# A change to a kernel

A Trainium2 kernel in raw Bass. Each change is traced through the code before it is run; then its result is given, and at the end why.

## The inputs

From the reference program:

~~~python
kernel_name = 'mk_decoder_postln_d1_seqx_r8_2ddfc9'
~~~

The reference program's inputs, by name, type and shape:

~~~text
x: float32 [16, 128, 256]
ctx_2048: float32 [16, 128, 256]
mask_Bx1xSxS_fk0: float32 [16, 1, 128, 128]
L0_attn_Wqkv: float32 [768, 256]
L0_attn_bqkv: float32 [768]
L0_attn_Wo: float32 [256, 256]
L0_attn_bo: float32 [256]
L0_xattn_Wq: float32 [256, 256]
L0_xattn_Wk: float32 [256, 256]
L0_xattn_Wv: float32 [256, 256]
L0_xattn_Wo: float32 [256, 256]
L0_xattn_gate: float32 [1, 32, 1, 1]
L0_ffn_wq: float32 [256, 2048]
L0_ffn_bq: float32 [2048]
L0_ffn_wk: float32 [256, 2048]
L0_ffn_bk: float32 [2048]
L0_ffn_wv: float32 [256, 2048]
L0_ffn_bv: float32 [2048]
L0_ffn_wo: float32 [2048, 256]
L0_ffn_bo: float32 [256]
L0_ffn_ln1_w: float32 [256]
L0_ffn_ln1_b: float32 [256]
L0_ffn_ln2_w: float32 [256]
L0_ffn_ln2_b: float32 [256]
L0_ffn_w_gate: float32 [256, 4]
L0_ffn_we1: float32 [4, 256, 256]
L0_ffn_be1: float32 [4, 256]
L0_ffn_we2: float32 [4, 256, 256]
L0_ffn_be2: float32 [4, 256]
~~~

## The kernel

This version passes the check below. Parts that the changes do not touch are left out, as marked.

~~~python
from contextlib import ExitStack
import numpy as np
import concourse.bass as bass
from concourse import mybir
F32 = mybir.dt.float32
F32R = mybir.dt.float32r
BF16 = mybir.dt.bfloat16
ALU = mybir.AluOpType
ACT = mybir.ActivationFunctionType
AX = mybir.AxisListType
EPS = 1e-5
FMAX = 3.4028234663852886e38
NB, S, D = 16, 128, 256
class Queue:
    def __init__(self, engine, sems):
        self.engine, self.sems, self.reached = engine, sems, {}
    def wait_ge(self, name, value):
        if self.reached.get(name, 0) < value:
            self.reached[name] = value
            self.engine.wait_ge(self.sems(name), value)
# ... lines 21 to 27 left out
def program(nc, I, out):
    ctx = ExitStack()
    sem = Sems(nc, ctx)
    def sb(name, shape, dt=F32, st=ctx):
        return st.enter_context(nc.sbuf_tensor(name, shape, dt))
    bank = [ctx.enter_context(nc.psum_tensor(f"bank{k}", [128, 512], F32)) for k in range(8)]
    X = sb("X", [128, NB, D])
    ident = sb("ident", [128, 128])
# ... lines 36 to 48 left out
    VPOOL = sb("vpool", [128, 256, 32], F32, st_ab)
    XTh = [sb(f"XTh{i}", [128, 2, 256], F32R, st_ab) for i in range(2)]
    XTl = [sb(f"XTl{i}", [128, 2, 256], F32R, st_ab) for i in range(2)]
# ... lines 52 to 57 left out
    OTf = sb("OTf", [128, 512], F32, st_ab)
    R, OS = OTf[:, 0:256], OTf[:, 256:512]
    rr = sb("rr", [128, 16], F32, st_ab)
    ON = sb("ON", [128, 256], F32, st_ab)
    OTh = sb("OTh", [128, 256], F32R, st_ab)
    OTl = sb("OTl", [128, 256], F32R, st_ab)
    Wh = [sb(f"{L}_Wh", [128, 2, 1024], F32R, st_ab) for L in "AB"]
    Wl = [sb(f"{L}_Wl", [128, 2, 1024], F32R, st_ab) for L in "AB"]
# ... lines 66 to 71 left out
    nmT = [[sb(f"A_nmT{i}", [48, 1, 128], BF16, st_ab) for i in range(2)],
           [sb(f"B_nmT{i}", [96, 2, 128], BF16, st_ab) for i in range(2)]]
    bcol = sb("A_bcol", [128, 6], F32, st_ab)
    tabsB = sb("B_tabs", [128, 3, 128], F32, st_ab)
    CX = sb("B_CX", [128, 2, 256], F32, st_ab)
    MK = [sb(f"B_MK{i}", [128, 2, 128], F32, st_ab) for i in range(2)]
    MT = [sb(f"B_MT{i}", [128, 2, 128], F32, st_ab) for i in range(2)]
# ... lines 79 to 83 left out
    QS = [[STK[:, 32 * i:32 * i + 16, :] for i in range(10)], [STK[:, 64 * j:64 * j + 32, :] for j in JB]]
    KS = [[STK[:, 32 * i + 16:32 * i + 32, :] for i in range(10)], [STK[:, 64 * j + 32:64 * j + 48, :] for j in JB]]
    AS = [STK[:, 64 * j + 48:64 * j + 64, :] for j in JB]
    VPA = [VPOOL[:, 16 * i:16 * i + 16, :] for i in range(10)]
# ... lines 88 to 91 left out
    ND, NH, NI, W, U, NK = (16, 8), (16, 32), (2, 4), (16, 8), (4, 16), (1, 2)
    RW = ({"q": 48, "k": 48}, {"q": 30, "k": 24, "a": 24})
    DR = [{k: [nc.dram_tensor(f"{'AB'[L]}dr{k}{i}", [2, RW[L][k] * NH[L] * 128], BF16, kind="Internal").ap()
               for i in range(2)] for k in RW[L]} for L in range(2)]
    DS = [[nc.dram_tensor(f"{'AB'[L]}ds{i}", [NK[L], 3 * NH[L], 128], BF16, kind="Internal").ap() for i in range(2)]
# ... lines 97 to 99 left out
    NA, NN = 64, 320
    def unit(n):
        L = int(n >= NA)
# ... lines 103 to 112 left out
    def v_xt(c, n):
        return c + 1 if c < 8 else 8 + 2 * (c - 8) + (1 if n else 2)
    def k_proj(c, ti):
        return 2 * c + ti if c < 8 else 16 + 3 * (c - 8) + ti
    def k_val(c, n, b):
        return 2 * c + b if c < 8 else 16 + 4 * (c - 8) + (0, 2, 1, 3)[2 * n + b]
# ... lines 119 to 134 left out
    def n_v(og, k):
        return 2 * (og - 16) + k
    def ones_sem(L, b):
        return ("ones_A", 160) if not L else (f"ones_B{b % 5}", 64)
    def step0(c):
        return 8 * c if c < 8 else NA + 32 * (c - 8)
    def pass2_unit(s):
        return s - 12 if s - 12 < NA and s >= 12 else s - 26 if s - 26 >= NA and s - 26 < NN else None
# ... lines 143 to 175 stand in the diff
            return e.matmul(o, ll, rh, start=False, stop=stop)
# ... lines 177 to 183 stand in the diff
                q.wait_ge("x_dve", 2 * cc + 2)
            else:
                q.wait_ge(f"ld_x{cc}", 16)
# ... lines 187 to 225 stand in the diff
            i3 = b % len(QS[L])
            if n % U[L] == 0:
# ... lines 228 to 233 left out
            if not L:
                q.wait_ge("identb", 1)
                e.matmul(bank[n % 2][:, :].rearrange("p (a b) -> p a b", a=4), causalTb[:, :],
                         identb[:, :].unsqueeze(1).to_broadcast([128, 4, 128]), start=True, stop=False, skip_group_check=True)
            for j, h in enumerate(hs):
                m = e.matmul(bank[n % 2][:, j * 128:j * 128 + 128], QS[L][i3][0:rows, h, :], (AS if kd else KS[L])[i3][0:rows, h % 16, :],
                             start=bool(L), stop=bool(L) or j == 3, skip_group_check=not L)
# ... lines 241 to 254 stand in the diff
            i3 = b % len(QS[L])
            kb = 2 + n % 2
            if n >= 2:
                m_ = n - 2
                if m_ >= NA and unit(m_)[2] == 0:
# ... lines 260 to 271 left out
        def pv(n):
            L, b, kd, t, i, hs = unit(n)
            g = b + 16 * L
            og = out_group(g, kd)
            first, last = (t, i) == (0, 0), (t, i) == (1, NI[L] - 1)
            c = g // 2
            q.wait_ge("e_act", n + 1)
            if first:
# ... lines 280 to 290 stand in the diff
            if first:
                q.wait_ge("ones", 1 + NI[1])
            vp = VPB[kd][b % 4]
            for den in range(2):
                for j, h in enumerate(hs):
                    lw = ones[:, i, :] if den else vp[:, h, :]
                    cs = den * 256 + t * 128
                    m = e.matmul(bank[4 + og % 2][32 * j:32 * j + 32, cs:cs + 128], lw, PT[n % 3][:, j * 128:j * 128 + 128],
                                 start=first and den == 0, stop=last and den == 1, skip_group_check=True)
# ... lines 300 to 326 stand in the diff
                for ti in range(2):
                    project(c, ti)
# ... lines 329 to 362 stand in the diff
        k = base + ln % slots
        e.bn_stats(stat[:, k, :], src).then_inc(sem(f"{name}_bn"), 1)
        q.wait_ge(f"{name}_bn", 3 * ln + 1)
        e.bn_aggr(mv[:, k, :], stat[:, k, :]).then_inc(sem(f"{name}_bn"), 1)
        q.wait_ge(f"{name}_bn", 3 * ln + 2)
        e.tensor_scalar(ve[:, k:k + 1], mv[:, k, 1:2], EPS, None, ALU.add).then_inc(sem(f"{name}_bn"), 1)
    def layernorm_power(e, q, ln, name, base=0, slots=8):
        k = base + ln % slots
        q.wait_ge("mhalf", 1)
        q.wait_ge(f"{name}_bn", 3 * ln + 3)
        e.tensor_tensor(rstd[:, k:k + 1], ve[:, k:k + 1], mhalf[:, 0:1], ALU.pow).then_inc(sem(f"{name}_pow"), 1)
    def layernorm_apply(e, q, dst, src, ln, name, base=0, slots=8):
        k = base + ln % slots
        q.wait_ge(f"{name}_pow", ln + 1)
        return e.tensor_scalar(dst, src, mv[:, k, 0:1], rstd[:, k:k + 1], ALU.subtract, ALU.mult)
    def dve_ab(e, steps):
        q = Queue(e, sem)
        def split_weights(L):
            for n in range(2):
                ns = slice(n * 1024, n * 1024 + 1024)
                q.wait_ge("w_act", 2 * L + n + 1)
                e.tensor_tensor(Wl[L][:, :, :].rearrange("p a b -> p (a b)")[:, ns], (WstA, WstB)[L][n],
# ... lines 385 to 391 stand in the diff
            tabs, tc = (tabsB, 0) if L else (tabsA, 3 * ti)
            kr = 2 * c + ti
            v4 = lambda a: a.rearrange("p f (b s) -> p (f b) s", b=2)
            q.wait_ge(*tabs_ready[L])
            q.wait_ge("ab_act", 2 * k_proj(c, ti) + 2)
            if kr:
                q.wait_ge("rp_pool", 3 * kr)
            e.tensor_tensor(v4(tt[:, 2:4, :]), v4(ab[:, :, :]), tabs[:, tc, :].unsqueeze(1).to_broadcast([128, 4, 128]),
                            ALU.mult).then_inc(sem("rp_dve"), 1)
        def clamp(c):
            mkf = MK[c % 2][:, :, :].rearrange("p a b -> p (a b)")
            q.wait_ge(f"ld_mk{c % 2}", 16 * ((c - 8) // 2 + 1))
            e.tensor_scalar(mkf, mkf, -FMAX, None, ALU.max).then_inc(sem("clamp"), 1)
        def maxima(n):
# ... lines 406 to 413 left out
            q.wait_ge("clamp", b // 2 + 1)
            mk = MK[(b // 2) % 2][:, b % 2, :]
            for j in range(4):
                sl = bank[kb][:, j * 128:j * 128 + 128]
# ... lines 418 to 420 left out
        def shift(g):
# ... lines 422 to 442 left out
        def mask2(n):
            L, b, kd, t, i, hs = unit(n)
            v4 = lambda a: a.rearrange("p (a b) -> p a b", a=4)
            q.wait_ge("mt_act", b // 2 + 1)
            q.wait_ge("t_pe", n + 1)
            q.wait_ge("pv_pe", n - 2)
            e.tensor_tensor(v4(PT[n % 3][:, :]), v4(bank[2 + n % 2][:, :]),
                            MT[(b // 2) % 2][:, b % 2, :].unsqueeze(1).to_broadcast([128, 4, 128]), ALU.add).then_inc(sem("mt_dve"), 1)
        def recip(g, kd):
            og = out_group(g, kd)
            ob = 4 + og % 2
            q.wait_ge("pv_pe", last_unit(g, kd) + 1)
            if og > 16:
                q.wait_ge("n_dve", n_v(og, 0))
# ... lines 457 to 461 left out
        def normalise(g, kd):
            L = g // 16
            og = out_group(g, kd)
            ob = 4 + og % 2
            q.wait_ge("n_dve", n_v(og, 1))
            if kd:
# ... lines 468 to 472 left out
                for t in range(2):
                    sl = slice(t * 128, t * 128 + 128)
# ... lines 475 to 483 left out
        def divide(g):
            v3 = lambda a: a.rearrange("p (h x) -> p h x", h=16)
# ... lines 486 to 496 stand in the diff
            if g:
# ... lines 498 to 504 stand in the diff
            L, b = divmod(g, 16)
            q.wait_ge("wo_pe", g + 1)
            if not L:
# ... lines 508 to 514 stand in the diff
            layernorm_apply(e, q, X[:, g % 16, :], z[:, :], g, "ln").then_inc(sem("x_dve"), 1)
        if steps.start == 0:
            q.wait_ge("ld_c", 48)
            e.tensor_copy(identb[:, :], ident[:, :]).then_inc(sem("identb"), 1)
            e.memset(mhalf[:, :], -0.5).then_inc(sem("mhalf"), 1)
            split_weights(0)
            for c in range(2):
                x_low(c, 0)
# ... lines 523 to 539 stand in the diff
            if n2 is not None and n2 >= NA and unit(n2)[2] == 0:
# ... lines 541 to 562 stand in the diff
            q.wait_ge("ld_w" + "AB"[L], 32)
            for n in range(2):
                ns = slice(n * 1024, n * 1024 + 1024)
                e.activation(Wh[L][:, :, :].rearrange("p a b -> p (a b)")[:, ns], (WstA, WstB)[L][n], ACT.Copy).then_inc(sem("w_act"), 1)
        def x_high(c, n):
            q.wait_ge("xt_pe", v_xt(c, n))
            if c > 8 or (c and not n):
                if c < 8:
                    q.wait_ge("v_pe", 2 * c)
                elif c == 8:
# ... lines 573 to 579 stand in the diff
            q.wait_ge("pj_pe", kp + 1)
            if c > 8 and ti == 0:
                q.wait_ge("sp_pool", 2 * kp - 1)
            elif kp:
                kr = 2 * c + ti - 1 if ti < 2 else 2 * c + 1
                q.wait_ge("rp_pool", 3 * kr + 2)
                q.wait_ge("rp_dve", kr + 1)
# ... lines 587 to 593 stand in the diff
                    m = e.activation(ab[:, hf, :], src, ACT.Identity, bias=bcol[:, 2 * ti + hf:2 * ti + hf + 1])
                m.then_inc(sem("ab_act"), 1)
        def split(c, ti, part):
            kp = k_proj(c, ti)
            pb = PB[kp % 2]
            if part == 0:
                if ti < 2:
                    q.wait_ge("rp_pool", 3 * (2 * c + ti) + 3)
                else:
                    q.wait_ge("ab_act", 2 * kp + 2)
                if kp >= 2:
                    co, to = (c - 1, ti) if c < 8 else (c, 0) if ti == 2 else (c - 1, ti + 1) if c > 8 else (c - 1, ti)
                    q.wait_ge(*dw_sem(co, to))
                e.activation(pb[:, 0, :, :], (ab if ti == 2 else y)[:, :, :], ACT.Copy).then_inc(sem("sp_act"), 1)
            else:
                q.wait_ge("sp_pool", 2 * kp + 1)
                e.activation(pb[:, 1, :, :], y[:, :, :], ACT.Copy).then_inc(sem("sp_act"), 1)
        def masks(c):
# ... lines 612 to 618 stand in the diff
            q.wait_ge("v_pe", k_val(c, n, b) + 1)
            if not L:
# ... lines 621 to 627 stand in the diff
                q.wait_ge("z_B", 1 + 2 * ((g - 16) % 4) + n)
# ... lines 629 to 635 stand in the diff
        def shift(g):
            L = g // 16
            nk, nh = NK[L], NH[L]
# ... lines 639 to 645 stand in the diff
            if L and kd == 0:
                q.wait_ge("mt_dve", v_masked(n))
# ... lines 648 to 652 left out
                e.activation(PT[n % 3][:, :], bank[2 + n % 2][:, :], ACT.Exp).then_inc(sem("e_act"), 1)
        def out_of_bank(g):
# ... lines 655 to 661 stand in the diff
                q.wait_ge("ld_A", 48)
                if g:
# ... lines 664 to 670 stand in the diff
                q.wait_ge("wo_pe", g)
                e.activation(OTh[:, :], ON[:, :], ACT.Copy).then_inc(sem("oh_act"), 1)
        if steps.start == 0:
            split_weights(0)
            for c in range(2):
                x_high(c, 0)
                evacuate(c, 0)
                split(c, 0, 0)
                split(c, 0, 1)
                evacuate(c, 1)
                split(c, 1, 0)
                split(c, 1, 1)
# ... lines 683 to 722 stand in the diff
            L = c // 8
            tabs, tc = (tabsB, 0) if L else (tabsA, 3 * ti)
            kr = 2 * c + ti
            v3 = lambda a: a.rearrange("p (b s) -> p b s", b=2)
            q.wait_ge(*tabs_ready[L])
            q.wait_ge("ab_act", 2 * k_proj(c, ti) + 2)
# ... lines 729 to 739 left out
            e.tensor_tensor(y[:, :, :], tt[:, 2:4, :], tt[:, 0:2, :], ALU.add).then_inc(sem("rp_pool"), 1)
        def split(c, ti, part):
            kp = k_proj(c, ti)
            pb = PB[kp % 2]
            q.wait_ge("sp_act", 2 * kp + part + 1)
            if part == 0:
                if ti == 2:
                    q.wait_ge("sp_pool", 2 * kp)
                e.tensor_tensor(y[:, :, :], (ab if ti == 2 else y)[:, :, :], pb[:, 0, :, :], ALU.subtract).then_inc(sem("sp_pool"), 1)
            else:
                q.wait_ge("sp_pool", 2 * kp + 1)
                e.tensor_tensor(pb[:, 2, :, :], y[:, :, :], pb[:, 1, :, :], ALU.subtract).then_inc(sem("sp_pool"), 1)
        def init_stack(i):
            p = 2 * JB[i]
# ... lines 754 to 760 stand in the diff
                q.wait_ge("w_dve", 4)
            elif (b, n) == (3, 1):
                q.wait_ge("z_dve", 16)
# ... lines 764 to 769 left out
        def add_adapter(g):
            q.wait_ge("n_dve", n_v(out_group(g, 1), 2))
            e.tensor_tensor(ON[:, :], ON[:, :], OS[:, :], ALU.add).then_inc(sem("n_pool"), 1)
        def out_low(g):
            q.wait_ge("oh_act", g + 1)
            q.wait_ge("n_pool", g - 15)
            e.tensor_tensor(OTl[:, :], ON[:, :], OTh[:, :].bitcast(F32), ALU.subtract).then_inc(sem("ol_pool"), 1)
        def add_bias(g):
# ... lines 778 to 780 left out
            e.tensor_tensor(X[:, g, :], X[:, g, :], boA, ALU.add).then_inc(sem("xb_pool"), 1)
        if steps.start == 0:
            for i in range(10):
                e.memset(VPA[i], 0.0).then_inc(sem("z_A"), 1)
            q.wait_ge("z_A", 10)
            e.memset(VPOOL[:, 0:160, 16:17], 1.0).then_inc(sem("z_A"), 1)
            for c in range(2):
                for ti in range(2):
                    rope(c, ti)
# ... lines 790 to 797 stand in the diff
            if s in (46, 54, 62, 70, 78):
                init_stack((46, 54, 62, 70, 78).index(s))
# ... lines 800 to 815 left out
            if s - 1 in ends:
                add_bias(ends[s - 1])
            if s - 1 in norms:
                g, kd = norms[s - 1]
# ... lines 820 to 835 stand in the diff
            e.dma_start(dst, src).then_inc(sem(name), 16)
        def parts_out(c, ti):
            L = c // 8
            k = "qka"[ti]
            kp = k_proj(c, ti)
            q.wait_ge("sp_pool", 2 * kp + 2)
            wv = DR[L][k][c % 2][:, 0:3 * ND[L] * NH[L] * 128].rearrange("b (a p t) -> b p a t", a=6, p=128)
            for b in range(2):
                load(wv[b], PB[kp % 2][:, :, :, b * 128:b * 128 + 128].rearrange("p a f t -> p (a f) t"), dw_sem(c, ti)[0])
        def stack_in(c, ti, b):
            L = c // 8
            k = "qka"[ti]
            nd = ND[L]
# ... lines 849 to 859 left out
            T = {"q": QS[L], "k": KS[L], "a": AS}[k][i3]
            rows = DR[L][k][c % 2].rearrange("b (r c) -> b r c", c=NH[L] * 128)
            for hg in range(1 + L):
                row = 64 * hg
                slot = 16 * hg if k == "q" else 0
                for part, m, rep in ((0, 1, 3), (1, 1, 2), (2, 1, 1)) if k == "q" else ((0, 3, 1), (0, 2, 1), (0, 1, 1)):
                    more = RW[L][k] - 3 * nd if part == 2 else 0
                    sr = rows[b, part * nd:(part + m) * nd + more, hg * 2048:hg * 2048 + 2048]
                    n = sr.shape[0]
                    if rep > 1:
# ... lines 870 to 882 stand in the diff
                row = 64 * hg + 48 if L else 96
                load(QS[L][b % (5 if L else 10)][row:row + 3 * nk, 16 * hg:16 * hg + 16, :], dv[:, 16 * hg:16 * hg + 16, :], shift_sem(g)[0])
        def ones_rows(i):
            q.wait_ge("z_S", i + 1)
            for T, r in ((KS[1], 48), (AS, 51)):
                for g in (0, 64):
                    load(T[i][g + r:g + r + 3, :, :], ot[0:3, :], f"ones_B{i}")
        def load_ctx(c):
            if c > 8:
                q.wait_ge("xt_pe", v_xt(c - 1, 1))
            load(CX[:, :, :], I["ctx"].rearrange("b p d -> p b d")[:, 2 * c - 16:2 * c - 14, :], "ld_cx")
        def load_mask(c):
            if c >= 10:
                q.wait_ge("m_dve", last_unit(2 * (c - 2) + 1, 0) + 1)
                q.wait_ge("mt_pe", c - 9)
            load(MK[c % 2][:, :, :], I["mask"].rearrange("b o p k -> p (b o) k")[:, 2 * c - 16:2 * c - 14, :], f"ld_mk{c % 2}")
        if steps.start == 0:
# ... lines 900 to 916 left out
            for i in range(10):
                load(KS[0][i][96:99, :, :], ot[0:3, :], "ones_A")
            for c in range(2):
                for ti in range(2):
                    parts_out(c, ti)
                    for b in range(2):
                        stack_in(c, ti, b)
            load_ctx(8)
# ... lines 925 to 951 stand in the diff
    st_ab.close()
# ... lines 953 to 1052 left out
    def norm_dve(e, q, c, k):
        b = k % 4
        bi = 4 * (c % 4) + b
        if k < 4:
# ... lines 1057 to 1060 left out
            e.bn_stats(stat[:, b, :], X[:, bi, :]).then_inc(sem("cn_bn"), 1)
            q.wait_ge("cn_bn", 9 * c + 2 * b + 1)
            e.bn_aggr(mv[:, b, :], stat[:, b, :]).then_inc(sem("cn_bn"), 1)
            if k == 3:
                q.wait_ge("cn_bn", 9 * c + 8)
                e.tensor_scalar(ve[:, 0:4], mv[:, 0:4, 1], EPS, None, ALU.add).then_inc(sem("cn_bn"), 1)
        else:
# ... lines 1068 to 1072 left out
            e.tensor_scalar(XN[:, b, :], X[:, bi, :], mv[:, b, 0:1], rstd[:, b:b + 1], ALU.subtract, ALU.mult).then_inc(sem("xn_dve"), 1)
# ... lines 1074 to 1082 left out
    def xt_act(e, q, c, t, o):
# ... lines 1084 to 1098 left out
        e.activation(XF[i][:, t, :], o[:, :], ACT.Identity, scale=wc[:, t:t + 1], bias=wc[:, 2 + t:3 + t]).then_inc(sem("xf_act"), 1)
        q.wait_ge("xf_act", 2 * c + t + 1)
        e.activation(XCh[i][:, t, :], XF[i][:, t, :], ACT.Copy).then_inc(sem("xh_act"), 1)
# ... lines 1102 to 1105 left out
    def pe_c(e):
        q = Queue(e, sem)
        def project(v, kq):
# ... lines 1109 to 1113 left out
            for t in range(2):
                cs = slice(kq * 512 + t * 256 + hh * 128, kq * 512 + t * 256 + hh * 128 + 128)
# ... lines 1116 to 1119 left out
        def values(v):
            c, r = divmod(v, 16)
            hp, hf = divmod(r, 2)
            o = turn_bank(q, ("v", v))
            for b in range(2):
                xs = slice((2 * hf + b) * 128, (2 * hf + b) * 128 + 128)
                for t in range(2):
                    cs = slice(1024 + t * 256, 1024 + t * 256 + 256)
# ... lines 1128 to 1140 left out
        def turn(u):
            q.wait_ge("pn_pool", u + 1)
            if u:
                q.wait_ge("pt_act", u)
            for b in range(4):
                bs = slice(b * 128, b * 128 + 128)
                m = e.transpose(bank[2][:, bs], Pt[u % 2][:, bs], ident[:, :])
            m.then_inc(sem("pt_pe"), 1)
        def pv(u):
            hp, hh = divmod(u % 16, 2)
            q.wait_ge("pt_act", u + 1)
            q.wait_ge("vc_act", 2 * (u // 2) + 2)
            if u:
                q.wait_ge("oc_dve", u)
            for b in range(4):
                bs = slice(b * 128, b * 128 + 128)
                m = e.matmul(bank[3][:, bs], V[hp % 2][:, b, hh * 128:hh * 128 + 128], PTC[:, bs], start=True, stop=True)
            m.then_inc(sem("oc_pe"), 1)
        def out_proj(u):
            c, r = divmod(u, 16)
            hp, hh = divmod(r, 2)
            cs = slice(1536 + hh * 256, 1536 + hh * 256 + 256)
# ... lines 1163 to 1213 left out
    def split_low(e, q, k):
        hi, lo, src = half(k)
        q.wait_ge("cw_act", k + 1)
        e.tensor_tensor(lo, src, hi.bitcast(F32), ALU.subtract).then_inc(sem("cw_dve"), 1)
    def dve_c(e):
        q = Queue(e, sem)
        def maxima(u):
# ... lines 1221 to 1223 left out
            for b in range(4):
                sl = bank[u % 2][:, b * 128:b * 128 + 128]
# ... lines 1226 to 1228 left out
        def rope(v, kq):
# ... lines 1230 to 1244 left out
        def out_low(u):
            q.wait_ge("oc_act", u + 1)
            if u:
                q.wait_ge("yc_pe", u)
            e.scalar_tensor_tensor(out=OCl[:, :], in0=bank[3][:, :], scalar=bcolC[:, 2, u % 16:u % 16 + 1], in1=OCh[:, :].bitcast(F32),
                                   op0=ALU.add, op1=ALU.subtract).then_inc(sem("oc_dve"), 1)
# ... lines 1251 to 1255 left out
        def residual(c):
            q.wait_ge("yc_pe", 16 * c + 16)
            for b in range(4):
                bi = 4 * c + b
                q.wait_ge("saved", 256)
                e.tensor_tensor(X[:, bi, :], bank[4 + b // 2][:, (b % 2) * 256:(b % 2) * 256 + 256], X[:, bi, :],
                                ALU.add).then_inc(sem("xc_dve"), 1)
# ... lines 1263 to 1297 left out
    def split_high(e, q, k):
        hi, lo, src = half(k)
# ... lines 1300 to 1303 left out
    def act_c(e):
        q = Queue(e, sem)
        def turn(u):
            q.wait_ge("pt_pe", u + 1)
            if u:
                q.wait_ge("oc_pe", u)
            e.activation(PTC[:, :], bank[2][:, :], ACT.Copy).then_inc(sem("pt_act"), 1)
# ... lines 1311 to 1320 left out
        def out_high(u):
            q.wait_ge("oc_pe", u + 1)
            if u:
                q.wait_ge("yc_pe", u)
            e.activation(OCh[:, :], bank[3][:, :], ACT.Identity, bias=bcolC[:, 2, u % 16:u % 16 + 1]).then_inc(sem("oc_act"), 1)
        def values(v):
            hp, hf = divmod(v % 16, 2)
            q.wait_ge("vc_pe", v + 1)
            if v >= 4:
                q.wait_ge("oc_pe", 2 * (v // 2 - 1))
            elif v >= 2:
                q.wait_ge("cw_dve", 4)
            e.activation(V[hp % 2][:, 2 * hf:2 * hf + 2, :].rearrange("p a b -> p (a b)"),
                         bank[7 - turns["v", v] % 2][:, :], ACT.Copy).then_inc(sem("vc_act"), 1)
# ... lines 1335 to 1374 left out
    def pool_c(e):
        q = Queue(e, sem)
        def rope(v, kq):
            q.wait_ge("rc_dve", 2 * v + kq + 1)
            if v >= 3:
                q.wait_ge("sc_pe", v - 2)
            else:
                q.wait_ge("cw_dve", v + 1)
            e.tensor_tensor(QK[v % 3][:, kq, :], t1b[kq][:, :], t2b[kq][:, :], ALU.add).then_inc(sem("rc_pool"), 1)
# ... lines 1384 to 1387 left out
        def residual(c):
            q.wait_ge("ld_boC", 16)
            for b in range(4):
                bi = 4 * c + b
                q.wait_ge("xc_dve", bi + 1)
                e.tensor_tensor(X[:, bi, :], X[:, bi, :], boC[:, :], ALU.add).then_inc(sem("xc_pool"), 1)
# ... lines 1394 to 1432 left out
    def sp_c(e):
        q = Queue(e, sem)
        def load_half(k):
            src = I["CW"][k // 2] if k < 16 else I["DW"]
# ... lines 1437 to 1618 left out
        def finish(j):
            layernorm_apply(e, q, X[:, j, :], yD[j % 2][:, :], j, "fn", 4, 4).then_inc(sem("f_dve"), 1)
# ... lines 1621 to 1791 left out
def layouts(a):
    f = {}
    pA, pB = halves(16, 16), halves(8, 32)
    W = np.asarray(a["L0_attn_Wqkv"]).T
# ... lines 1796 to 1807 left out
        cs = slice(hp * 256, hp * 256 + 256)
# ... lines 1809 to 1829 left out
def kernel(**inputs):
# ... lines 1831 to 1834 left out
    I = {k: nc.dram_tensor("in_" + k, v.shape, mybir.dt.from_np(v.dtype), kind="ExternalInput").ap()
# ... lines 1836 to 1840 left out
~~~

## The check

Each version is built for the chip and then run in the instruction-level simulator with its race detector on. The run must end, and the outputs must be finite and agree with the reference within bounds. A version can fail by a data race, a semaphore race, a deadlock, NaN or inf, wrong values, a read of memory that it has not written, or a refusal by the build. The simulator fills memory that was never written with NaN and refuses most reads of bytes that still belong to an earlier tile.

## Change 1, to the kernel above

~~~diff
--- before.py
+++ after.py
@@ -143,33 +143,57 @@
     def pv_unit(s):
         return pass2_unit(s - 2)
     STEPS = NN + 26 + 2 + 12
-    def at(s):
-        if s < 48:
-            return s // 8 + 2, s % 8
-        if s < NA:
-            return 8, s - 48
-        c = 8 + (s - NA) // 32
-        return c + 1, (s - NA) % 32
-    XT0 = {"A": 0, "B8": 2, "B": 8}
-    XT1 = {"A": None, "B8": 0, "B": 6}
-    PROJ = {"A": (1, 3), "B8": (3, 5, 7), "B": (10, 14, 18)}
-    MASK = {"A": None, "B8": 9, "B": 21}
-    VAL = {"A": (5, 6), "B8": (10, 12, 11, 13), "B": (20, 26, 24, 30)}
-    def phase(c):
-        return "A" if c < 8 else "B8" if c == 8 else "B"
+    def bg0(c):
+        return 8 * (c - 2) if c < 9 else NA + 32 * (c - 9)
+    def places(A, B8, B):
+        return {bg0(c) + r: (c, k) for c in range(2, 16) for k, r in enumerate(A if c < 8 else B8 if c == 8 else B)}
+    xts = places((0,), (1, 0), (8, 6))
+    projs = places((1, 5), (1, 5, 9), (10, 14, 18))
+    masked = places((), (7,), (21,))
+    vals = places((3, 6), (4, 12, 8, 13), (20, 26, 24, 30))
     def shift_step(g):
         return 4 * g + 4 if g < 16 else NA + 16 * (g - 16) + 16
     def norm_step(g, kd):
         return NA + 16 * (g - 16) + 8 * kd + 36
     def wo_step(g):
-        return 4 * g + 22 if g < 16 else norm_step(g, 1) + 3
+        return 4 * g + 23 if g < 16 else norm_step(g, 1) + 3
     ends = {4 * g + 18: g for g in range(16)}
     shifts = {shift_step(g): g for g in range(32)}
     norms = {norm_step(g, kd): (g, kd) for g in range(16, 32) for kd in range(2)}
     wos = {wo_step(g): g for g in range(32)}
+    def small_products(s):
+        if s in xts:
+            yield ("xt",) + xts[s]
+        if s in projs:
+            yield ("pj",) + projs[s]
+        if s in masked:
+            yield "mt", masked[s][0]
+        if s in vals:
+            yield "v", vals[s][0], vals[s][1] // 2, vals[s][1] % 2
+        if s - 2 in shifts:
+            yield "sh", shifts[s - 2]
+        if s - 1 in ends:
+            yield "to", ends[s - 1]
+        if s - 3 in ends:
+            yield "tb", ends[s - 3]
+        if s in wos:
+            yield "wo", wos[s]
+    home = {}
+    for c in range(2):
+        for key in (("xt", c, 0), ("pj", c, 0), ("pj", c, 1), ("v", c, 0, 0), ("v", c, 0, 1)):
+            home[key] = bank[5 + len(home) % 3]
+    for s_ in range(STEPS):
+        for key in small_products(s_):
+            home[key] = bank[5 + len(home) % 3] if s_ < 86 else bank[6 + len(home) % 2]
     def pe_ab(e, steps):
         q = Queue(e, sem)
-        b6, b7 = [("ld_c", 48)], [("ld_c", 48)]
+        free = {}
+        def turn(key, name, value):
+            o = home[key]
+            if id(o) in free:
+                q.wait_ge(*free[id(o)])
+            free[id(o)] = name, value
+            return o
         def mm3(o, lh, ll, rh, rl, start, stop):
             e.matmul(o, lh, rh, start=start, stop=False)
             e.matmul(o, lh, rl, start=False, stop=False)
@@ -177,7 +201,7 @@
         def transpose_in(c, n):
             L, cc = divmod(c, 8)
             q.wait_ge("ld_c", 48)
-            q.wait_ge(*b6[0])
+            o = turn(("xt", c, n), "xt_dve", v_xt(c, n))
             if n:
                 q.wait_ge("ld_cx", 16 * (cc + 1))
             elif L:
@@ -187,39 +211,35 @@
             for b in range(2):
                 src = CX[:, b, :] if n else X[:, 2 * cc + b, :]
                 for t in range(2):
-                    m = e.transpose(bank[6][:, t * 256 + b * 128:t * 256 + b * 128 + 128], src[:, t * 128:t * 128 + 128], ident[:, :])
+                    m = e.transpose(o[:, t * 256 + b * 128:t * 256 + b * 128 + 128], src[:, t * 128:t * 128 + 128], ident[:, :])
             m.then_inc(sem("xt_pe"), 1)
-            b6[0] = ("xt_dve", v_xt(c, n))
         def project(c, ti):
             L = c // 8
             n = 1 if ti == 2 else 0
             q.wait_ge("w_dve", 2 * L + 2)
             q.wait_ge("xt_dve", v_xt(c, n))
-            q.wait_ge(*b6[0])
+            o = turn(("pj", c, ti), "ab_act", 2 * k_proj(c, ti) + 2)
             for hf in range(2):
                 for t in range(2):
                     cs = slice((256 if ti else 0) + hf * 128, (256 if ti else 0) + hf * 128 + 128)
-                    m = mm3(bank[6][:, hf * 256:hf * 256 + 256], Wh[L][:, t, cs], Wl[L][:, t, cs], XTh[n][:, t, :], XTl[n][:, t, :],
+                    m = mm3(o[:, hf * 256:hf * 256 + 256], Wh[L][:, t, cs], Wl[L][:, t, cs], XTh[n][:, t, :], XTl[n][:, t, :],
                             t == 0, t == 1)
             m.then_inc(sem("pj_pe"), 1)
-            b6[0] = ("ab_act", 2 * k_proj(c, ti) + 2)
         def masks(c):
             q.wait_ge("clamp", c - 7)
-            q.wait_ge(*b6[0])
+            o = turn(("mt", c), "mt_act", c - 7)
             for b in range(2):
-                m = e.transpose(bank[6][:, b * 128:b * 128 + 128], MK[c % 2][:, b, :], ident[:, :])
+                m = e.transpose(o[:, b * 128:b * 128 + 128], MK[c % 2][:, b, :], ident[:, :])
             m.then_inc(sem("mt_pe"), 1)
-            b6[0] = ("mt_act", c - 7)
         def values(c, n, b):
             L = c // 8
             xs = slice(b * 128, b * 128 + 128)
             q.wait_ge("w_dve", 2 * L + 2)
             q.wait_ge("xt_dve", v_xt(c, n))
-            q.wait_ge(*b6[0])
+            o = turn(("v", c, n, b), "v_act", k_val(c, n, b) + 1)
             for t in range(2):
-                m = mm3(bank[6][:, 0:256], XTh[n][:, t, xs], XTl[n][:, t, xs], Wh[L][:, t, 512:768], Wl[L][:, t, 512:768], t == 0, t == 1)
+                m = mm3(o[:, 0:256], XTh[n][:, t, xs], XTl[n][:, t, xs], Wh[L][:, t, 512:768], Wl[L][:, t, 512:768], t == 0, t == 1)
             m.then_inc(sem("v_pe"), 1)
-            b6[0] = ("v_act", k_val(c, n, b) + 1)
         def pass1(n):
             L, b, kd, t, i, hs = unit(n)
             rows = 128 if L else 96
@@ -241,14 +261,12 @@
             m.then_inc(sem("s_pe"), 1)
         def shift(g):
             L = g // 16
-            gv = bank[7][:, :].bitcast(BF16)
             q.wait_ge("sh_dve", sh_v(g, 5 if L else 4))
             q.wait_ge("identb", 1)
-            q.wait_ge(*b7[0])
+            gv = turn(("sh", g), "sh_act", g + 1)[:, :].bitcast(BF16)
             for kd in range(NK[L]):
                 m = e.transpose(gv[0:3 * NH[L], kd * 128:kd * 128 + 128], nmb[L][:, kd, :, :].rearrange("p a b -> p (a b)"), identb[:, :])
             m.then_inc(sem("sh_pe"), 1)
-            b7[0] = ("sh_act", g + 1)
         def pass2(n):
             L, b, kd, t, i, hs = unit(n)
             rows = 128 if L else 99
@@ -280,11 +298,13 @@
                 q.wait_ge("v_act", k_val(c, kd, g % 2) + 1)
                 if og >= 18:
                     q.wait_ge("n_dve", n_v(og - 2, 2))
-                elif og >= 2:
-                    q.wait_ge("ot_act", og - 1)
+                elif og == 17:
+                    q.wait_ge(*free[id(bank[5])])
+                elif og:
+                    q.wait_ge("ot_act", min(og, 16))
             if not L:
                 for j, h in enumerate(hs):
-                    m = e.matmul(bank[4 + g % 2][32 * j:32 * j + 32, n % 4 * 128:n % 4 * 128 + 128], VPA[b % 10][:, h, :],
+                    m = e.matmul(bank[4][32 * j:32 * j + 32, n % 4 * 128:n % 4 * 128 + 128], VPA[b % 10][:, h, :],
                                  PT[n % 3][:, j * 128:j * 128 + 128], start=True, stop=True, skip_group_check=True)
                 m.then_inc(sem("pv_pe"), 1)
                 return
@@ -300,27 +320,24 @@
             m.then_inc(sem("pv_pe"), 1)
         def turn_out(g):
             q.wait_ge("ot_act", g + 1)
-            q.wait_ge(*b7[0])
+            o = turn(("to", g), "on_dve", 2 * g + 2)
             for k in range(4):
-                m = e.transpose(bank[7][:, k * 128:k * 128 + 128], OTf[:, k * 128:k * 128 + 128], ident[:, :])
+                m = e.transpose(o[:, k * 128:k * 128 + 128], OTf[:, k * 128:k * 128 + 128], ident[:, :])
             m.then_inc(sem("ot_pe"), 1)
-            b7[0] = ("on_dve", 2 * g + 2)
         def turn_back(g):
             q.wait_ge("on_dve", 2 * g + 2)
-            q.wait_ge(*b7[0])
+            o = turn(("tb", g), "ol_dve", g + 1)
             for t in range(2):
-                m = e.transpose(bank[7][:, t * 128:t * 128 + 128], ON[:, t * 128:t * 128 + 128], ident[:, :])
+                m = e.transpose(o[:, t * 128:t * 128 + 128], ON[:, t * 128:t * 128 + 128], ident[:, :])
             m.then_inc(sem("bt_pe"), 1)
-            b7[0] = ("ol_dve", g + 1)
         def out_proj(g):
             L = g // 16
             q.wait_ge("ol_dve" if not L else "ol_pool", g + 1 if not L else g - 15)
-            q.wait_ge(*b7[0])
+            o = turn(("wo", g), "z_dve", g + 1)
             for t in range(2):
                 sl = slice(t * 128, t * 128 + 128)
-                m = mm3(bank[7][:, 0:256], OTh[:, sl], OTl[:, sl], Wh[L][:, t, 768:1024], Wl[L][:, t, 768:1024], t == 0, t == 1)
+                m = mm3(o[:, 0:256], OTh[:, sl], OTl[:, sl], Wh[L][:, t, 768:1024], Wl[L][:, t, 768:1024], t == 0, t == 1)
             m.then_inc(sem("wo_pe"), 1)
-            b7[0] = ("z_dve", g + 1)
         if steps.start == 0:
             for c in range(2):
                 transpose_in(c, 0)
@@ -329,34 +346,27 @@
                 for b in range(2):
                     values(c, 0, b)
         for s in steps:
-            c, r = at(s)
-            ph = phase(c)
             if s < NN:
                 pass1(s)
-            if c < 16:
-                if r == XT1[ph]:
-                    transpose_in(c, 1)
-                if r == XT0[ph]:
-                    transpose_in(c, 0)
+            if pass2_unit(s) is not None:
+                pass2(pass2_unit(s))
+            if pv_unit(s) is not None:
+                pv(pv_unit(s))
+            if s in xts:
+                transpose_in(*xts[s])
+            if s in projs:
+                project(*projs[s])
+            if s in masked:
+                masks(masked[s][0])
+            if s in vals:
+                c, k = vals[s]
+                values(c, k // 2, k % 2)
             if s - 2 in shifts:
                 shift(shifts[s - 2])
-            if pass2_unit(s) is not None:
-                pass2(pass2_unit(s))
-            if c < 16:
-                for ti in range(len(PROJ[ph])):
-                    if r == PROJ[ph][ti]:
-                        project(c, ti)
-                if r == MASK[ph]:
-                    masks(c)
-                for k in range(len(VAL[ph])):
-                    if r == VAL[ph][k]:
-                        values(c, k // 2, k % 2)
-            if pv_unit(s) is not None:
-                pv(pv_unit(s))
             if s - 1 in ends:
                 turn_out(ends[s - 1])
-            if s - 2 in ends:
-                turn_back(ends[s - 2])
+            if s - 3 in ends:
+                turn_back(ends[s - 3])
             if s in wos:
                 out_proj(wos[s])
     def layernorm_stats(e, q, src, ln, name, base=0, slots=8):
@@ -385,7 +395,7 @@
                                 Wh[L][:, :, :].rearrange("p a b -> p (a b)")[:, ns].bitcast(F32), ALU.subtract).then_inc(sem("w_dve"), 1)
         def x_low(c, n):
             q.wait_ge("xt_act", v_xt(c, n))
-            e.tensor_tensor(XTl[n][:, :, :].rearrange("p a b -> p (a b)"), bank[6][:, :],
+            e.tensor_tensor(XTl[n][:, :, :].rearrange("p a b -> p (a b)"), home["xt", c, n][:, :],
                             XTh[n][:, :, :].rearrange("p a b -> p (a b)").bitcast(F32), ALU.subtract).then_inc(sem("xt_dve"), 1)
         def rope(c, ti):
             L = c // 8
@@ -486,11 +496,11 @@
             q.wait_ge("ot_pe", g + 1)
             if g:
                 q.wait_ge("on_dve", 2 * g)
-            e.reciprocal(rr[:, :], v3(bank[7][:, :])[:, :, 16]).then_inc(sem("on_dve"), 1)
+            e.reciprocal(rr[:, :], v3(home["to", g][:, :])[:, :, 16]).then_inc(sem("on_dve"), 1)
             q.wait_ge("on_dve", 2 * g + 1)
             if g:
                 q.wait_ge("bt_pe", g)
-            e.tensor_tensor(v3(ON[:, :]), v3(bank[7][:, :])[:, :, 0:16], rr[:, :].unsqueeze(2).to_broadcast([128, 16, 16]),
+            e.tensor_tensor(v3(ON[:, :]), v3(home["to", g][:, :])[:, :, 0:16], rr[:, :].unsqueeze(2).to_broadcast([128, 16, 16]),
                             ALU.mult).then_inc(sem("on_dve"), 1)
         def out_low(g):
             q.wait_ge("oh_act", g + 1)
@@ -498,7 +508,7 @@
                 q.wait_ge("wo_pe", g)
             for t in range(2):
                 sl = slice(t * 128, t * 128 + 128)
-                m = e.scalar_tensor_tensor(out=OTl[:, sl], in0=bank[7][:, sl], scalar=bcol[:, 4 + t:5 + t], in1=OTh[:, sl].bitcast(F32),
+                m = e.scalar_tensor_tensor(out=OTl[:, sl], in0=home["tb", g][:, sl], scalar=bcol[:, 4 + t:5 + t], in1=OTh[:, sl].bitcast(F32),
                                            op0=ALU.add, op1=ALU.subtract)
             m.then_inc(sem("ol_dve"), 1)
         def residual(g):
@@ -508,7 +518,7 @@
                 q.wait_ge("xb_pool", g + 1)
             if g:
                 q.wait_ge("x_dve", g)
-            e.tensor_tensor(z[:, :], bank[7][:, 0:256], X[:, b, :], ALU.add).then_inc(sem("z_dve"), 1)
+            e.tensor_tensor(z[:, :], home["wo", g][:, 0:256], X[:, b, :], ALU.add).then_inc(sem("z_dve"), 1)
             q.wait_ge("z_dve", g + 1)
             layernorm_stats(e, q, z[:, :], g, "ln")
         def finish(g):
@@ -523,17 +533,18 @@
                 rope(c, 0)
                 rope(c, 1)
         for s in steps:
-            c, r = at(s)
-            ph = phase(c)
             if s == 8:
                 split_weights(1)
             if s < NN:
                 maxima(s)
-            if c < 16:
-                if r == XT1[ph]:
-                    x_low(c, 1)
-                if r == XT0[ph]:
-                    x_low(c, 0)
+            if s - 2 in ends:
+                divide(ends[s - 2])
+            if s - 4 in ends:
+                out_low(ends[s - 4])
+            if s - 1 in wos:
+                residual(wos[s - 1])
+            if s - 1 in xts:
+                x_low(*xts[s - 1])
             if s in shifts:
                 shift(shifts[s])
             n2 = pass2_unit(s)
@@ -541,22 +552,14 @@
                 mask2(n2)
             if s in norms:
                 recip(*norms[s])
-            if c < 16:
-                for ti in range(2):
-                    if r == PROJ[ph][ti] + 1:
-                        rope(c, ti)
-                if MASK[ph] is not None and r == MASK[ph] - 1:
-                    clamp(c)
+            if s - 2 in projs and projs[s - 2][1] < 2:
+                rope(*projs[s - 2])
+            if s + 3 in masked:
+                clamp(masked[s + 3][0])
             if s - 1 in norms:
                 normalise(*norms[s - 1])
-            if s - 1 in wos:
-                residual(wos[s - 1])
-            if s - 1 in ends:
-                divide(ends[s - 1])
-            if s - 2 in ends:
-                out_low(ends[s - 2])
-            if s - 2 in wos:
-                finish(wos[s - 2])
+            if s - 3 in wos:
+                finish(wos[s - 3])
     def act_ab(e, steps):
         q = Queue(e, sem)
         def split_weights(L):
@@ -573,7 +576,7 @@
                     q.wait_ge("v_pe", 16)
                 else:
                     q.wait_ge("v_pe", k_val(c - 1, n, 1) + 1)
-            e.activation(XTh[n][:, :, :].rearrange("p a b -> p (a b)"), bank[6][:, :], ACT.Copy).then_inc(sem("xt_act"), 1)
+            e.activation(XTh[n][:, :, :].rearrange("p a b -> p (a b)"), home["xt", c, n][:, :], ACT.Copy).then_inc(sem("xt_act"), 1)
         def evacuate(c, ti):
             L = c // 8
             kp = k_proj(c, ti)
@@ -587,7 +590,7 @@
             if not L:
                 q.wait_ge("ld_A", 48)
             for hf in range(2):
-                src = bank[6][:, hf * 256:hf * 256 + 256]
+                src = home["pj", c, ti][:, hf * 256:hf * 256 + 256]
                 if L:
                     m = e.activation(ab[:, hf, :], src, ACT.Copy, scale=1.0 if ti else float(1.0 / np.sqrt(8.0)))
                 else:
@@ -612,7 +615,7 @@
             q.wait_ge("mt_pe", c - 7)
             if c >= 10:
                 q.wait_ge("mt_dve", 8 * (2 * (c - 8) - 2))
-            e.activation(MT[c % 2][:, :, :].rearrange("p a b -> p (a b)"), bank[6][:, 0:256], ACT.Copy).then_inc(sem("mt_act"), 1)
+            e.activation(MT[c % 2][:, :, :].rearrange("p a b -> p (a b)"), home["mt", c][:, 0:256], ACT.Copy).then_inc(sem("mt_act"), 1)
         def values(c, n, b):
             L = c // 8
             g = 2 * c + b
@@ -621,7 +624,7 @@
                 q.wait_ge("z_A", 11)
                 if g >= 10:
                     q.wait_ge("pv_pe", last_unit(g - 10, 0) + 1)
-                e.activation(VPA[g % 10][:, :, 0:16], bank[6][:, 0:256].rearrange("p (h x) -> p h x", h=16), ACT.Copy).then_inc(sem("v_act"), 1)
+                e.activation(VPA[g % 10][:, :, 0:16], home["v", c, n, b][:, 0:256].rearrange("p (h x) -> p h x", h=16), ACT.Copy).then_inc(sem("v_act"), 1)
                 return
             else:
                 vp, nd = VPB[n][(g - 16) % 4], 8
@@ -629,7 +632,7 @@
                 if g >= 20:
                     q.wait_ge("pv_pe", last_unit(g - 4, n) + 1)
             vv = vp.rearrange("p (g i) x -> p g i x", i=NI[L])
-            src = bank[6][:, 0:256].rearrange("p (g i x) -> p g i x", i=NI[L], x=nd)
+            src = home["v", c, n, b][:, 0:256].rearrange("p (g i x) -> p g i x", i=NI[L], x=nd)
             for i in range(NI[L]):
                 m = e.activation(vv[:, :, i, nd * i:nd * i + nd], src[:, :, i, :], ACT.Copy)
             m.then_inc(sem("v_act"), 1)
@@ -639,7 +642,7 @@
             q.wait_ge("sh_pe", g + 1)
             if g >= 2 and g != 16 and g != 17:
                 q.wait_ge(f"shift_d{'AB'[L]}{g % 2}", 16 * ((g - 16 * L) // 2))
-            e.activation(nmT[L][g % 2][:, :, :].rearrange("p a b -> p (a b)"), bank[7][:, :].bitcast(BF16)[0:3 * nh, 0:nk * 128],
+            e.activation(nmT[L][g % 2][:, :, :].rearrange("p a b -> p (a b)"), home["sh", g][:, :].bitcast(BF16)[0:3 * nh, 0:nk * 128],
                          ACT.Copy).then_inc(sem("sh_act"), 1)
         def exps(n):
             L, b, kd, t, i, hs = unit(n)
@@ -655,7 +658,7 @@
             q.wait_ge("pv_pe", last_unit(g, 0) + 1)
             if g:
                 q.wait_ge("ot_pe", g)
-            e.activation(OTf[:, :], bank[4 + g % 2][:, :], ACT.Copy).then_inc(sem("ot_act"), 1)
+            e.activation(OTf[:, :], bank[4][:, :], ACT.Copy).then_inc(sem("ot_act"), 1)
         def out_high(g):
             if g < 16:
                 q.wait_ge("bt_pe", g + 1)
@@ -664,7 +667,7 @@
                     q.wait_ge("wo_pe", g)
                 for t in range(2):
                     sl = slice(t * 128, t * 128 + 128)
-                    m = e.activation(OTh[:, sl], bank[7][:, sl], ACT.Identity, bias=bcol[:, 4 + t:5 + t])
+                    m = e.activation(OTh[:, sl], home["tb", g][:, sl], ACT.Identity, bias=bcol[:, 4 + t:5 + t])
                 m.then_inc(sem("oh_act"), 1)
             else:
                 q.wait_ge("n_pool", g - 15)
@@ -683,40 +686,32 @@
                 values(c, 0, 0)
                 values(c, 0, 1)
         for s in steps:
-            c, r = at(s)
-            ph = phase(c)
             if s == 8:
                 split_weights(1)
                 q.wait_ge("ld_g", 16)
                 e.activation(tg[:, :], gt[:, :], ACT.Tanh).then_inc(sem("tanh"), 1)
-            if c < 16:
-                if r == XT1[ph]:
-                    x_high(c, 1)
-                if r == XT0[ph]:
-                    x_high(c, 0)
-            if s - 2 in shifts:
-                shift(shifts[s - 2])
+            if s in ends:
+                out_of_bank(ends[s])
+            if s - 4 in ends:
+                out_high(ends[s - 4])
+            if s - 1 in xts:
+                x_high(*xts[s - 1])
+            if s - 3 in shifts:
+                shift(shifts[s - 3])
+            if s - 1 in projs:
+                evacuate(*projs[s - 1])
+            if s - 1 in masked:
+                masks(masked[s - 1][0])
+            if s - 1 in vals:
+                c, k = vals[s - 1]
+                values(c, k // 2, k % 2)
             if pass2_unit(s) is not None:
                 exps(pass2_unit(s))
-            if s in ends:
-                out_of_bank(ends[s])
-            if s - 2 in ends:
-                out_high(ends[s - 2])
             if s - 1 in norms and norms[s - 1][1]:
                 out_high(norms[s - 1][0])
-            if c < 16:
-                for ti in range(len(PROJ[ph])):
-                    if r == PROJ[ph][ti]:
-                        evacuate(c, ti)
-                for ti in range(len(PROJ[ph])):
-                    for part in range(2):
-                        if r == PROJ[ph][ti] + 2 + part:
-                            split(c, ti, part)
-                if r == MASK[ph]:
-                    masks(c)
-                for k in range(len(VAL[ph])):
-                    if r == VAL[ph][k]:
-                        values(c, k // 2, k % 2)
+            for part, d in ((0, 4), (1, 6)):
+                if s - d in projs:
+                    split(*projs[s - d], part)
     def pool_ab(e, steps):
         q = Queue(e, sem)
         def rope(c, ti):
@@ -754,7 +749,7 @@
             for k in (p, p + 1):
                 q.wait_ge("pv_pe", last_unit(k + 10 if k < 6 else k, 0) + 1)
             for T in (QS[1][i], KS[1][i], AS[i]):
-                m = e.memset(T, 0.0)
+                m = e.memset(T.bitcast(F32), 0.0)
             m.then_inc(sem("z_S"), 1)
         def init_values(b, n):
             if (b, n) in ((0, 0), (0, 1)):
@@ -790,8 +785,6 @@
                     split(c, ti, 0)
                     split(c, ti, 1)
         for s in steps:
-            c, r = at(s)
-            ph = phase(c)
             if s == 44:
                 init_values(0, 0)
                 init_values(0, 1)
@@ -820,16 +813,13 @@
                 if kd:
                     add_adapter(g)
                     out_low(g)
-            if c < 16:
-                for ti in range(len(PROJ[ph])):
-                    for part in range(2):
-                        if r == PROJ[ph][ti] + 2 + part:
-                            split(c, ti, part)
-                for ti in range(2):
-                    if r == PROJ[ph][ti] + 1:
-                        rope(c, ti)
-            if s - 1 in wos:
-                layernorm_power(e, q, wos[s - 1], "ln")
+            for part, d in ((0, 4), (1, 6)):
+                if s - d in projs:
+                    split(*projs[s - d], part)
+            if s - 2 in projs and projs[s - 2][1] < 2:
+                rope(*projs[s - 2])
+            if s - 2 in wos:
+                layernorm_power(e, q, wos[s - 2], "ln")
     def sp_ab(e, steps):
         q = Queue(e, sem)
         def load(dst, src, name):
@@ -870,13 +860,17 @@
                         sr = sr.unsqueeze(0).to_broadcast([rep, n, 2048])
                     load(T[row:row + n * rep, slot:slot + 16, :], sr, stack_sem(L, bl, k)[0])
                     row += n * rep
-        def shift(g):
+        def shift_out(g):
+            L, b = divmod(g, 16)
+            ds = DS[L][b % 2]
+            name = f"shift_d{'AB'[L]}{b % 2}"
+            q.wait_ge("sh_act", g + 1)
+            load(ds.rearrange("k p t -> p k t"), nmT[L][b % 2][:, :, :], name)
+        def shift_in(g):
             L, b = divmod(g, 16)
             nk = NK[L]
             ds = DS[L][b % 2]
             name = f"shift_d{'AB'[L]}{b % 2}"
-            q.wait_ge("sh_act", g + 1)
-            load(ds.rearrange("k p t -> p k t"), nmT[L][b % 2][:, :, :], name)
             q.wait_ge(name, 16 * (b // 2 + 1))
             dv = ds.rearrange("k (p h) t -> (k p) h t", p=3)
             for hg in range(1 + L):
@@ -925,27 +919,26 @@
             load_mask(8)
             load_mask(9)
         for s in steps:
-            c, r = at(s)
-            ph = phase(c)
-            if s in (46, 54, 62, 70, 78):
-                ones_rows((46, 54, 62, 70, 78).index(s))
-            if 8 <= c < 15 and r == 8:
-                load_ctx(c + 1)
-            if 10 <= c < 16 and r == 0:
-                load_mask(c)
-            if s - 2 in shifts:
-                shift(shifts[s - 2])
-            if c < 16:
-                for ti in range(len(PROJ[ph])):
-                    if r == PROJ[ph][ti] + 4:
-                        parts_out(c, ti)
-                        stack_in(c, ti, 0)
-                        if c <= 8:
-                            stack_in(c, ti, 1)
-                    if c > 8 and r == PROJ[ph][ti] + 6:
-                        stack_in(c, ti, 1)
-            if s - 3 in wos and wos[s - 3] >= 16:
-                b = wos[s - 3] - 16
+            if s - 4 in (46, 54, 62, 70, 78):
+                ones_rows((46, 54, 62, 70, 78).index(s - 4))
+            for c in range(8, 15):
+                if s == bg0(c) + 8 + 2 * (c == 8):
+                    load_ctx(c + 1)
+            for c in range(10, 16):
+                if s == bg0(c):
+                    load_mask(c)
+            if s - 4 in shifts:
+                shift_in(shifts[s - 4])
+            if s - 3 in shifts:
+                shift_out(shifts[s - 3])
+            if s - 9 in projs:
+                c, ti = projs[s - 9]
+                for b in range(2):
+                    stack_in(c, ti, b)
+            if s - 7 in projs:
+                parts_out(*projs[s - 7])
+            if s - 4 in wos and wos[s - 4] >= 16:
+                b = wos[s - 4] - 16
                 q.wait_ge("x_dve", b + 17)
                 load(x2d[b], X[:, b, :], "saved")
     PE1 = 341
~~~

### Trace

1. The hunks, in the diff's order:
   - The step tables become dicts (`xts`, `projs`, `masked`, `vals`). `wo_step` for A moves from 4g+22 to 4g+23. `home` deals small products over banks 5 to 7 before step 86 and over 6 and 7 afterwards.
   - In `pe_ab`, `b6`/`b7` become `turn` with a `free` table. `transpose_in`, `project`, `masks`, `values`, `shift`, `turn_out`, `turn_back` and `out_proj` write `home` banks.
   - `pv` of layer A uses bank 4 only, with new `ot_act` waits and a wait on bank 5's release for og 17.
   - The PE step body is reordered: pass1, pass2, pv, then small products. `turn_back` moves to `ends`+3.
   - DVE, ACT and SP get reordered step bodies and lags; in Pool's step body only the lags change. Their reads of banks 6 and 7 become reads of `home`.
   - Pool's `init_stack` memset gets a `.bitcast(F32)`. SP's `shift` is split into `shift_out` and `shift_in`.

2. Does `home` deal in the same order as PE issues? `small_products` yields xt, pj, mt, v, sh (s-2), to (s-1), tb (s-3), wo. The PE body issues in that order, and the prologue loop matches as well: per c, xt, two pj, two v. So `free[id(o)]` always holds the immediately previous user of that bank. The wait value is that user's consumer count, for example `("ab_act", 2 * k_proj(c, ti) + 2)`. Closed by these matching lists.

3. Can layer B's accumulation banks meet the small products? og 16 is in bank 4 and og 17 in bank 5. Unit 72 is the first with kd 1, and its pv is at step 72+26+2 = 100. Small products leave bank 5 from step 86 on, and `q.wait_ge(*free[id(bank[5])])` covers the last one. Bank 4 for og 16 waits `ot_act` 16. Closed.

4. Layer A's single bank 4: pv of group g runs at steps 4g+14 to 4g+17, and `out_of_bank(g)` at ACT step 4g+18. The first pv of g+1, at PE step 4g+18, waits `ot_act` g+1. For g = 0 there is no wait and no earlier user. For g = 15, og 16 waits `min(16, 16)`. Closed.

5. Do the table entries overwrite each other? c = 2..7 occupy 0..47, c = 8 occupies 48..63, and c = 9 starts at 64, since `bg0(9) = NA`. Inside a chunk the offsets of each dict differ. Wos for A end at 83 and for B begin at 111. No key is lost.

6. Liveness for layer A, a middle trip, c = 5: bg0 = 24. PE step 24 transposes x, and PE step 25 does `pass1(25)`, pass2, pv, then `project(5, 0)`, which waits `xt_dve` 6. That value comes from `x_low` at DVE step 25 after `x_high` at ACT step 25. What stands before `x_high` on ACT in step 25? `out_of_bank` needs 25 in `ends` and `out_high` needs 21 in `ends`; `ends` holds only even numbers, so neither is there. On DVE, `maxima(25)` comes first, and `pass1(25)` stands ahead of the project on PE. This trip moves on.

7. Liveness for c = 8, where the spacing differs. `xts = places((0,), (1, 0), (8, 6))` with bg0(8) = 48 gives `xts[48] = (8, 1)` and `xts[49] = (8, 0)`. `projs = places((1, 5), (1, 5, 9), ...)` gives `projs[49] = (8, 0)`. So the transpose of the query input and the first projection that uses it stand in the same PE step, 49. `project(8, 0)` has n = 0 and executes `q.wait_ge("xt_dve", v_xt(c, n))` with `v_xt(8, 0)` = 8 + 0 + 2 = 10. `x_low(8, 1)` supplies only 9, so the tenth increment has to be `x_low(8, 0)`.

8. Where does that increment lie? DVE has `if s - 1 in xts: x_low(*xts[s - 1])`, so `x_low(8, 0)` is in DVE step 50. It waits `xt_act` 10, from `x_high(8, 0)`, which ACT issues under `if s - 1 in xts`, also in step 50. What does ACT issue ahead of it there? The order is `out_of_bank(ends[s])`, then `out_high(ends[s - 4])`, then `x_high`. `ends` = 4g+18, so 50 is g = 8 and 46 is g = 7: both run.

9. `out_of_bank(8)` waits `pv_pe` up to unit 35, and pv(35) is in PE step 49 (49-2-12 = 35), ahead of the projection. It also waits `ot_pe` 8, from `turn_out(7)` at PE step 47. Both can be met.

10. `out_high(7)` executes `q.wait_ge("bt_pe", g + 1)`, value 8. The eighth `bt_pe` increment is `turn_back(7)`, issued by `if s - 3 in ends` at PE step 46+3 = 49. In the PE body of step 49 that line stands after `project(*projs[s])`. So does PE reach `turn_back(7)` before the projection's wait is met? The wait is an instruction on PE's own stream, ahead of the transposes. The Trainium skill's architecture overview gives each engine its own instruction stream with semaphores as the only synchronisation, and its tensor engine page lets only weight loads be pulled ahead. Matmuls keep program order.

11. The cycle is therefore: PE at `project(8, 0)` waits `xt_dve` 10; DVE at `x_low(8, 0)` waits `xt_act` 10; ACT stands at `out_high(7)` before `x_high(8, 0)` and waits `bt_pe` 8; PE issues that only after the projection. Could `Queue.reached` suppress one of these waits? It skips only values already waited for on that engine. PE had seen at most 9 for `xt_dve`, and ACT had waited at most `bt_pe` 7, from `out_high(6)`. Neither is skipped. All deciding lines are printed.

12. A likely second arm: `maxima(50)` precedes `x_low` in DVE step 50, and `pass1(50)` is behind the same projection. Its wait stands in left-out lines, so it is not needed here.

13. The remaining places, briefly. For c ≥ 9, xt is at 6 and 8 and pj begins at 10, so PE has a step in between and the cycle does not recur. `shift_out` at s-3 stands before `shift_in` at s-4 of the same group, one step later, and its DMA count is waited under `name`. `T.bitcast(F32)` keeps a 4-byte view if STK has two-byte elements with even runs; the declaration is left out.

14. Weighing: the cycle of steps 7 to 11 does not depend on timing, because every wait in it is fixed by program order on PE, ACT and DVE at steps 49 and 50. No earlier race appears in the printed lines. The forecast is that the run stops around step 49, with the three engines waiting on one another.

Verdict before the run: it deadlocks (chance of passing: 3 in 100).

### Result

The version deadlocked.

~~~text
DeadlockException: Deadlock detected!
simulate(): machine quiescent with 11 timeline(s) still parked — deadlock:
  Core 0: PE waits for DVE, DVE waits for PE.
  Core 0: PE is stuck at I-11211 (EventSemaphore, just before kernel.py:198): xt_dve (Sem244) is 9 and must be >= 10. DVE I-5571 (TensorTensor, kernel.py:398) would add 1, but comes 3 instructions after I-5566, where DVE is stuck; 14 more instructions would add to it.
  Core 0: DVE is stuck at I-5566 (TensorReduce, kernel.py:421): s_pe (Sem245) is 50 and must be >= 51. PE I-11231 (Matmult, kernel.py:259) would add 1, but comes 19 instructions after I-11211, where PE is stuck; 269 more instructions would add to it.
  Core 0: PL is stuck at I-1239 (EventSemaphore, just before kernel.py:746): sp_act (Sem183) is 31 and must be >= 32. ACT I-2716 (Activation, kernel.py:613) would add 1, but comes 12 instructions after I-2698, where ACT is stuck; 48 more instructions would add to it.
  Core 0: SP is stuck at I-296 (DMACopy, kernel.py:826): sh_act (Sem129) is 11 and must be >= 12. ACT I-2711 (Activatio
~~~

## Trying a fix

Steps 7 to 11 found it; step 12 named the second arm. PE lacks `xt_dve` 10 at `project(8, 0)`; `x_low(8, 0)` follows DVE's reduction, likely `maxima(50)`, needing `s_pe` 51. Repair: put a PE step between transpose and projection, keeping n=1 first. The message is cut inside SP's entry.

~~~diff
--- before.py
+++ after.py
@@ -148,5 +148,5 @@
     def places(A, B8, B):
         return {bg0(c) + r: (c, k) for c in range(2, 16) for k, r in enumerate(A if c < 8 else B8 if c == 8 else B)}
-    xts = places((0,), (1, 0), (8, 6))
+    xts = places((0,), (0, -1), (8, 6))
     projs = places((1, 5), (1, 5, 9), (10, 14, 18))
     masked = places((), (7,), (21,))
~~~

The transposes of c = 8 move to steps 47 and 48. `x_low(8, 0)` then stands in DVE step 49, behind only `pass1(49)`, and `x_high(8, 0)` comes before `out_high(7)`. The `home` rotation changes only inside steps 47 and 48; recounting its `turn` waits to step 61 found every consumer reachable. The order of `v_xt` holds. Later layer B steps and left-out waits could still hide a second fault. Chance of passing: 77 in 100.

The patched version passed the check.

The patched version passed in the simulator and was not run on a chip. The patch cures the fault: one changed tuple moves c = 8's transposes to PE steps 47 and 48 and leaves the projection in step 49. No whole PE step lies between transpose and projection, as the proposal said: they stand in the adjacent steps 48 and 49, and `pass1(49)` comes between them. It keeps the whole change and gives up only those two placements. The reduction's name and part of the `turn` recount rested on left-out lines.

## Why change 1 failed

The deciding rule comes from the code: each engine's program order against its waits. A DVE consumer such as `x_low`, placed one step after its producer, stands behind that later step's reduction, so PE may not wait for its result before the later step's pass 1.

The old tables had no such cycle for B8: `XT0` was 2 and `PROJ` began at 3, with `x_low` in the transpose's own step.

The Trainium skill's architecture overview gives engines separate instruction streams synchronised only by semaphores, so a chip would hang as well (not run).

The trace in hindsight. The forecast was right. Steps 7 and 8 decided it, finding transpose and projection in the same PE step, 49, with the needed increment in DVE step 50.

Step 11 is false at "DVE at `x_low(8, 0)` waits `xt_act` 10": DVE never gets there, being stuck earlier at a reduction that waits for `s_pe`. Even past the reduction, `out_low(7)` stands before `x_low(8, 0)` in DVE step 50 and waits `oh_act` 8, which comes from `out_high(7)`. Its "All deciding lines are printed" does not hold for the reported cycle, since the reduction's wait is in left-out lines. Step 14's "three engines waiting on one another" is likewise not what the message reports, which is a cycle of PE and DVE.

Step 12 named that arm but set it aside, its wait being in left-out lines; the message settles it. The ACT arm of step 10 recounts correctly, but the part of the message shown gives neither ACT's line nor its wait, so that ACT stood there is only likely. The patched version lacks that arm, since `x_high(8, 0)` moves to ACT step 49, ahead of `out_high(7)` in step 50.

To carry over. When consumers are moved one schedule step after their producer, check every table entry for a second use placed in the producer's own step, and list what the consumer's engine must finish first in the later step.
